# A change to a kernel

A Trainium2 kernel in raw Bass for eight cores. Each change is traced through the code before it is run; then its result is given, and at the end why.

## The inputs

From the reference program:

~~~python
kernel_name = 'mk_seq_preln_d1_jaxref_1024_432f44'
def setup_inputs(seed: int = 0):
    np.random.seed(seed)
    _w = jnp.asarray
    def _L0_attn_setup():
        import jax, jax.numpy as jnp
        import numpy as np
        B, T, D = (4, 4096, 1024)
        def _rmsnorm(y, w):
            return y * jax.lax.rsqrt(jnp.mean(y * y, axis=-1, keepdims=True) + 1e-06) * w
        key = jax.random.key(seed)
        ks = jax.random.split(key, 6)
        std = np.sqrt(2.0 / D).astype(np.float32)
        return {'x': jax.random.normal(ks[0], (B, T, D), dtype=jnp.float32), 'Wr': jax.random.normal(ks[1], (D, D), dtype=jnp.float32) * std, 'Wk': jax.random.normal(ks[2], (D, D), dtype=jnp.float32) * std, 'Wv': jax.random.normal(ks[3], (D, D), dtype=jnp.float32) * std, 'Wo': jax.random.normal(ks[4], (D, D), dtype=jnp.float32) * std, 'decay': jnp.ones((D,), dtype=jnp.float32) * 0.99, 'ln_w': jnp.ones((D,), dtype=jnp.float32)}
    _L0_attn_in = _L0_attn_setup()
    def _L0_ffn_setup():
        import jax, jax.numpy as jnp
        import numpy as np
        ALPHA = 1.0
        key = jax.random.key(seed)
        ks = jax.random.split(key, 7)
        B, S, IN, OUT = (8, 8192, 1024, 1024)
        RANK, DDIM, UDIM = (4, 100, 50)
        return {'hidden_states': jax.random.normal(ks[0], (B, S, IN), dtype=jnp.float32), 'W': jax.random.normal(ks[1], (OUT, IN), dtype=jnp.float32) * 0.02, 'b': jax.random.normal(ks[2], (OUT,), dtype=jnp.float32) * 0.02, 'lora_down': jax.random.normal(ks[3], (RANK, DDIM), dtype=jnp.float32) * 0.1, 'lora_up': jax.random.normal(ks[4], (UDIM, RANK), dtype=jnp.float32) * 0.1, 'down_aux': jax.random.normal(ks[5], (DDIM, IN), dtype=jnp.float32) * 0.03, 'up_aux': jax.random.normal(ks[6], (OUT, UDIM), dtype=jnp.float32) * 0.03}
    _L0_ffn_in = _L0_ffn_setup()
    _d = {
        "L0_attn_x": _L0_attn_in["x"],
        "L0_attn_Wr": _L0_attn_in["Wr"],
        "L0_attn_Wk": _L0_attn_in["Wk"],
        "L0_attn_Wv": _L0_attn_in["Wv"],
        "L0_attn_Wo": _L0_attn_in["Wo"],
        "L0_attn_decay": _L0_attn_in["decay"],
        "L0_attn_ln_w": _L0_attn_in["ln_w"],
        "L0_ffn_W": _L0_ffn_in["W"],
        "L0_ffn_b": _L0_ffn_in["b"],
        "L0_ffn_lora_down": _L0_ffn_in["lora_down"],
        "L0_ffn_lora_up": _L0_ffn_in["lora_up"],
        "L0_ffn_down_aux": _L0_ffn_in["down_aux"],
        "L0_ffn_up_aux": _L0_ffn_in["up_aux"],
    }
    _x0 = _d["L0_attn_x"]
    _d["L0_attn_x"] = jax.random.normal(jax.random.fold_in(jax.random.key(seed), 1), (4, 4096, 1024), dtype=_x0.dtype)
    del _x0
    return _d
~~~

## The kernel

This version passes the check below. Parts that the changes do not touch are left out, as marked.

~~~python
import numpy as np
import contextlib
import ml_dtypes
import concourse.bass as bass
import concourse.mybir as mybir
from concourse.bass_utils import run_bass_kernel_spmd
F32 = mybir.dt.float32
BF16 = mybir.dt.bfloat16
AF = mybir.ActivationFunctionType
ALU = mybir.AluOpType
B, T, D = 4, 4096, 1024
HALF = 2048
LN_CAP = 23.025850929940457
NP, NO, NG = 16, 32, 16
def build_nc():
# ... lines 16 to 18 left out
    x_own = dram("x_own", [HALF, D])
    x_pre = dram("x_pre", [HALF, D])
# ... lines 21 to 31 left out
    id_h = nc.dram_tensor("ident", [128, 128], BF16, kind="ExternalInput").ap()
    out_h = dram("out", [HALF, D], kind="ExternalOutput")
    with contextlib.ExitStack() as stk:
        def sb(name, shape, dtype):
            return stk.enter_context(nc.sbuf_tensor(name, shape, dtype))
        def sem(name):
            return stk.enter_context(nc.semaphore(name))
        WK = sb("WK", [128, 8192], BF16)
        WV = sb("WV", [128, 8192], BF16)
        WR = sb("WR", [128, 8192], BF16)
        WO = sb("WO", [128, 8192], BF16)
# ... lines 43 to 49 stand in the diff
        XR = [sb(f"XR{k}", [128, D], F32) for k in range(2)]
        ET = [sb(f"ET{k}", [128, 1024], F32) for k in range(2)]
        KP = sb("KP", [128, 1024], F32)
        STA = [sb(f"STA{k}", [128, 512], F32) for k in range(2)]
        TH = [sb(f"TH{k}", [128, 512], F32) for k in range(2)]
        iota = sb("iota", [128, 1024], F32)
# ... lines 56 to 61 stand in the diff
        lnd = sb("lnd", [128, 8], F32)
        nld = sb("nld", [128, 8], F32)
        cE = sb("cE", [128, 8], F32)
        tb = sb("tb", [128, 4], F32)
        bpre = sb("bpre", [128, 16], F32)
        bown = sb("bown", [128, 32], F32)
        acc = sb("acc", [128, 16], F32)
        carry = sb("carry", [128, 8], F32)
        kc_ = sb("kconst", [128, 4], F32)
        bn = sb("bn", [128, 4 * 12], F32)
        mv = sb("mv", [128, 48 * 2], F32)
# ... lines 73 to 80 left out
        PS = stk.enter_context(nc.psum_tensor("PS", [128, 8 * 512], F32))
        da = yT[0:100, 4096:5120]
        m1 = yT[0:4, 5120:6144]
        uaT = yT[0:50, 6144:7168]
        m2 = yT[0:50, 7168:8192]
        d_cst = sem("d_cst")
        d_x = [sem(f"d_x{k}") for k in range(8)]
        d_wk = [sem(f"d_wk{k}") for k in range(8)]
        d_wv = [sem(f"d_wv{k}") for k in range(8)]
        d_wr = [sem(f"d_wr{k}") for k in range(8)]
        d_wf = [sem(f"d_wf{k}") for k in range(2)]
        d_wo = [sem(f"d_wo{k}") for k in range(2)]
# ... lines 93 to 105 stand in the diff
        v_bn2, v_mv2, v_ve2 = sem("v_bn2"), sem("v_mv2"), sem("v_ve2")
        v_sq = sem("v_sq")
        v_uk, v_uv = sem("v_uk"), sem("v_uv")
        v_car = sem("v_car")
        v_st, v_cc, v_y = sem("v_st"), sem("v_cc"), sem("v_y")
        v_ss, v_x1, v_oa, v_out = sem("v_ss"), sem("v_x1"), sem("v_oa"), sem("v_out")
# ... lines 112 to 118 stand in the diff
        g_inv = sem("g_inv")
        block = stk.enter_context(nc.Block())
        def bank(k, n=1):
            return PS[:, k * 512:(k + n) * 512]
        def lnT_chunk(c):
            q, r = (c // 4) % 4, c % 4
# ... lines 125 to 131 stand in the diff
            return yT[:, o:o + 512]
        def y_chunk(g, m):
            o = ((g // 4) % 2) * 4096 + m * 512 + (g % 4) * 128
            return yT[:, o:o + 128]
        def x_tile(c):
            if c < 8:
                return (XT + X1 + XR)[c]
            return XT[(c - 8) % 3]
        def x_sem(c):
            if c < 8:
                return d_x[c], 16
            return d_x[(c - 8) % 3], 16 * ((c - 8) // 3 + 2)
# ... lines 144 to 156 stand in the diff
        def kp_own(i):
            return KP[:, (i % 2) * 512:(i % 2 + 1) * 512]
# ... lines 159 to 254 stand in the diff
                    ins = e.matmul(psum[:, h * 256:(h + 1) * 256],
                                   W[:, m * 1024 + kc * 128:m * 1024 + (kc + 1) * 128],
                                   lnT[:, o:o + 256], start=(kc == 0), stop=(kc == 7))
                return ins
            def proj(psum, W, m, q):
                for kc in range(8):
                    o = (q % 4) * 4096 + kc * 512
                    ins = e.matmul(psum, W[:, m * 1024 + kc * 128:
                                           m * 1024 + (kc + 1) * 128],
                                   lnT[:, o:o + 512], start=(kc == 0), stop=(kc == 7))
                return ins
            def k_bank(n):
# ... lines 267 to 295 stand in the diff
            proj(bank(3), WK, 1, 1).then_inc(p_k, 1)
            proj(bank(7), WV, 1, 1).then_inc(p_v, 1)
            for n in range(2, NP):
                blk, m = n // 8, n % 8
                if n < 8:
                    e.wait_ge(d_wk[m], 16)
                if n == 8:
                    block_ready(2)
                e.wait_ge(v_uk, n - 1)
                proj(bank(k_bank(n)), WK, m, 2 * blk)
                if n == 8:
                    for c in turns_of(n):
                        turn(c)
                    e.wait_ge(v_uv, n)
                    proj(bank(v_bank(n)), WV, m, 2 * blk)
                    block_ready(3)
                proj(bank(k_bank(n) + 1), WK, m, 2 * blk + 1).then_inc(p_k, 1)
                if n < 8:
                    e.wait_ge(d_wv[m], 16)
                if n != 8:
                    for c in turns_of(n):
                        turn(c)
                    e.wait_ge(v_uv, 1 if n == 2 else n)
                    proj(bank(v_bank(n)), WV, m, 2 * blk)
                proj(bank(v_bank(n) + 1), WV, m, 2 * blk + 1).then_inc(p_v, 1)
            def low_rank(k):
                pair = 2 if k % 2 == 0 else 4
                if k == 0:
                    e.wait_ge(v_uk, 16)
                    e.wait_ge(d_lora, 64)
                elif k == 1:
                    e.wait_ge(v_uv, 16)
                    e.wait_ge(v_m, 1)
                elif k == 2:
                    e.wait_ge(v_m, 2)
                else:
                    e.wait_ge(v_m, k - 1)
                for j in range(2):
                    cols = slice(j * 512, (j + 1) * 512)
                    if k == 0:
                        ins = e.matmul(bank(pair + j)[0:4, :], ldT[:], da[:, cols],
                                       start=True, stop=True)
                    elif k == 1:
                        ins = e.matmul(bank(pair + j)[0:50, :], luT[:], m1[:, cols],
                                       start=True, stop=True)
                    else:
                        kc = k - 2
                        ins = e.matmul(bank(pair + j),
                                       m2[:, kc * 128:(kc + 1) * 128],
                                       uaT[:, cols], start=True, stop=True)
# ... lines 346 to 356 stand in the diff
                if g == 0:
                    e.wait_ge(g_wo, 8)
                    e.wait_ge(v_m, 10)
                elif g == 13:
                    e.wait_ge(v_uv, 16 + NO)
                elif g >= 14:
                    e.wait_ge(v_x1, g - 1)
                else:
                    e.wait_ge(v_x1, g)
                o = o_bank(g)
                for m in range(8):
                    for j in range(2):
                        ins = e.matmul(bank(o + j), y_chunk(g, m),
                                       WO[:, m * 1024 + j * 512:
                                          m * 1024 + (j + 1) * 512],
# ... lines 372 to 402 stand in the diff
                if b == 0:
                    e.wait_ge(d_wr[m], 16)
                if i >= 1:
                    e.wait_ge(a_th, i)
                proj(bank(0), WR, m, 4 + b).then_inc(p_r, 1)
                if b == 0:
                    for k in ((0,), (1,), (2,), (3,), (4,), (5,), (6, 7), (8, 9))[m]:
# ... lines 410 to 430 stand in the diff
            def stats(c):
                s, n = x_sem(c)
                e.wait_ge(s, n)
                o = (c % 4) * 12
                x = x_tile(c)
                if c >= 4:
                    e.wait_ge(v_mv, c - 3)
                e.bn_stats(bn[:, o:o + 6], x[:, 0:512]).then_inc(v_bn, 1)
                e.bn_stats(bn[:, o + 6:o + 12], x[:, 512:1024]).then_inc(v_bn, 1)
                e.wait_ge(v_bn, 2 * c + 2)
                e.bn_aggr(mv[:, 2 * c:2 * c + 2], bn[:, o:o + 12]).then_inc(v_mv, 1)
                e.wait_ge(v_mv, c + 1)
                e.tensor_scalar_add(ve[:, c:c + 1], mv[:, 2 * c + 1:2 * c + 2], 1e-5
# ... lines 444 to 449 stand in the diff
            e.tensor_scalar_add(e8[:], e8[:], 1.0).then_inc(v_pro, 1)
            e.wait_ge(v_pro, 1)
            e.reciprocal(dec[:], e8[:]).then_inc(v_pro, 1)
            e.wait_ge(v_pro, 2)
            e.tensor_scalar_max(dec[:], dec[:], 1e-7).then_inc(v_pro, 1)
            for b in range(4):
                e.tensor_scalar_add(tb[:, b:b + 1], cst[:, 17:18], 512.0 * b
                                    ).then_inc(v_pro, 1)
            for c in range(5, 8):
                stats(c)
            e.wait_ge(a_pro, 2)
# ... lines 461 to 464 left out
            for b in range(4):
                e.tensor_scalar(bown[:, 8 * b:8 * b + 8], lnd[:], tb[:, b:b + 1],
                                LN_CAP, ALU.mult, ALU.add).then_inc(v_pro, 1)
            for n in range(NP):
# ... lines 469 to 475 left out
                e.scalar_tensor_tensor(KP[:], ET[n % 2][:], cE[:, m:m + 1],
                                       bank(2 * (n % 2), 2), ALU.min, ALU.mult
                                       ).then_inc(v_uk, 1)
                stats(8 + n)
                e.wait_ge(p_v, n + 1)
                e.wait_ge(v_uk, n + 1)
                e.scalar_tensor_tensor(KP[:], KP[:], 1.0, bank(6 if n == 1 else 4, 2),
                                       ALU.mult, ALU.mult,
# ... lines 484 to 487 left out
            e.tensor_scalar(carry[:], carry[:], cst[:, 16:17], None, ALU.mult
                            ).then_inc(v_car, 1)
            def low_rank(k):
                pair = 2 if k % 2 == 0 else 4
                e.wait_ge(p_m, k + 1)
                if k == 0:
                    e.tensor_copy(m1, bank(pair, 2)[0:4, :]).then_inc(v_m, 1)
                elif k == 1:
                    e.tensor_copy(m2, bank(pair, 2)[0:50, :]).then_inc(v_m, 1)
                else:
                    kc = k - 2
                    e.wait_ge(d_wf[kc % 2], 16 * (kc // 2 + 1))
                    e.tensor_tensor(WF[:, kc * 1024:(kc + 1) * 1024],
                                    wf_stage[kc % 2][:], bank(pair, 2), ALU.add
                                    ).then_inc(v_m, 1)
            def gate(i):
                b, m = i // 8, i % 8
                e.wait_ge(a_th, i + 1)
                e.wait_ge(v_st, i + 1)
                if b >= 2:
                    e.wait_ge(p_o, 4 * (b - 1))
                e.scalar_tensor_tensor(y_tile(b, m), TH[i % 2][:], 1.0,
                                       STA[i % 2][:], ALU.add, ALU.mult
                                       ).then_inc(v_y, 1)
                e.tensor_copy(carry[:, m:m + 1], STA[i % 2][:, 511:512]
                              ).then_inc(v_cc, 1)
            def sum_squares(g):
                e.wait_ge(p_s, g + 1)
# ... lines 516 to 522 stand in the diff
                e.tensor_scalar(sqe[:, g:g + 1], ssq[:, g:g + 1], 1.0 / 1024.0, 4e-6,
                                ALU.mult, ALU.add).then_inc(v_sq, 1)
# ... lines 525 to 536 stand in the diff
                e.bn_stats(bn[:, o:o + 6], x1[:, 0:512]).then_inc(v_bn2, 1)
                e.bn_stats(bn[:, o + 6:o + 12], x1[:, 512:1024]).then_inc(v_bn2, 1)
                e.wait_ge(v_bn2, 2 * g + 2)
                e.bn_aggr(mv[:, 64 + 2 * g:66 + 2 * g], bn[:, o:o + 12]
                          ).then_inc(v_mv2, 1)
                e.wait_ge(v_mv2, g + 1)
# ... lines 543 to 557 stand in the diff
                e.wait_ge(p_k, 16 + i + 1)
                e.wait_ge(a_e, 16 + i + 1)
                e.scalar_tensor_tensor(kp_own(i), e_own(i), 1.0, bank(6),
                                       ALU.min, ALU.mult).then_inc(v_uk, 1)
                if i > done:
                    gate(done)
                    done += 1
                e.wait_ge(p_v, 16 + i + 1)
                e.wait_ge(v_uk, 16 + i + 1)
                e.tensor_tensor(kp_own(i), kp_own(i), bank(7), ALU.mult
                                ).then_inc(v_uv, 1)
                e.wait_ge(v_uv, 16 + i + 1)
                if b == 0:
                    e.wait_ge(v_car, 2)
                else:
                    e.wait_ge(v_cc, i - 7)
                e.tensor_tensor_scan(out=STA[i % 2][:],
                                     data0=dec[:, m:m + 1].to_broadcast([128, 512]),
                                     data1=kp_own(i), initial=carry[:, m:m + 1],
                                     op0=ALU.mult, op1=ALU.add).then_inc(v_st, 1)
# ... lines 578 to 624 stand in the diff
                e.activation(out=lnc_of(c)[:], in_=x_tile(c)[:], func=AF.Identity,
                             bias=nb[:, c:c + 1], scale=rs[:, c:c + 1]
                             ).then_inc(a_ap, 1)
# ... lines 628 to 634 stand in the diff
            def decay_prefix(n):
                blk, m = n // 8, n % 8
                if n >= 2:
                    e.wait_ge(v_uk, n - 1)
                e.activation(out=ET[n % 2][:], in_=iota[:], func=AF.Exp,
                             scale=nld[:, m:m + 1],
                             bias=bpre[:, n:n + 1]).then_inc(a_e, 1)
            def decay_own(i):
                m = i % 8
                if i < 4:
                    e.wait_ge(v_uk, 15 + i // 2)
                else:
                    e.wait_ge(v_uk, 16 + i - 3)
                e.activation(out=e_own(i), in_=iota[:, 0:512], func=AF.Exp,
                             scale=lnd[:, m:m + 1],
                             bias=bown[:, i:i + 1]).then_inc(a_e, 1)
            def tanh(i):
                e.wait_ge(p_r, i + 1)
                if i >= 2:
                    e.wait_ge(v_y, i - 1)
                e.activation(out=TH[i % 2][:], in_=bank(0), func=AF.Tanh, scale=0.5
# ... lines 656 to 675 stand in the diff
                    e.activation(out=e8[:], in_=cst[:, 0:8], func=AF.Exp, scale=-1.0
                                 ).then_inc(a_pro, 1)
                if c == 5:
                    e.wait_ge(v_pro, 3)
                    e.activation(out=lnd[:], in_=dec[:], func=AF.Ln
                                 ).then_inc(a_pro, 1)
                    e.wait_ge(a_pro, 2)
                    e.activation(out=cE[:], in_=lnd[:], func=AF.Exp, scale=2047.0,
                                 bias=kc_[:, 0:1]).then_inc(a_pro, 1)
            evacuate(7)
            e.wait_ge(g_init, 1)
            e.wait_ge(v_pro, 10)
            decay_prefix(0)
            decay_prefix(1)
            for n in range(NP):
# ... lines 691 to 697 stand in the diff
                    for c in turns_of(n):
                        evacuate(c)
            e.wait_ge(v_pro, 14)
            decay_own(0)
# ... lines 702 to 723 stand in the diff
                if c == 0:
                    e.wait_ge(v_kc, 2)
                e.tensor_tensor(rs[:, c:c + 1], ve[:, c:c + 1], kc_[:, 2:3], ALU.pow
                                ).then_inc(g_rs, 1)
                e.wait_ge(g_rs, c + 1)
                e.tensor_scalar(nb[:, c:c + 1], mv[:, 2 * c:2 * c + 1],
                                rs[:, c:c + 1], -1.0, ALU.mult, ALU.mult
                                ).then_inc(g_nb, 1)
            def rsqrt_gate(g):
                e.wait_ge(v_sq, g + 1)
                e.tensor_tensor(inv[:, g:g + 1], sqe[:, g:g + 1], kc_[:, 2:3], ALU.pow
                                ).then_inc(g_inv, 1)
            def rsqrt_second(g):
                c = 32 + g
                e.wait_ge(v_ve2, g + 1)
                e.tensor_tensor(rs[:, c:c + 1], ve[:, c:c + 1], kc_[:, 2:3], ALU.pow
                                ).then_inc(g_rs2, 1)
                e.wait_ge(g_rs2, g + 1)
                e.tensor_scalar(nb[:, c:c + 1], mv[:, 2 * c:2 * c + 1],
                                rs[:, c:c + 1], -1.0, ALU.mult, ALU.mult
                                ).then_inc(g_nb2, 1)
# ... lines 745 to 750 stand in the diff
            weights(WK, Wk_h, 1, d_wk)
            rsqrt_first(1)
            weights(WV, Wv_h, 1, d_wv)
            rsqrt_first(2)
            e.iota(iota[:], pattern=[[1, 1024]], base=0, channel_multiplier=0,
                   allow_small_or_imprecise_dtypes=True).then_inc(g_init, 1)
            for m in range(2, 7):
                rsqrt_first(m + 1)
                weights(WK, Wk_h, m, d_wk)
                weights(WV, Wv_h, m, d_wv)
            weights(WK, Wk_h, 7, d_wk)
            weights(WV, Wv_h, 7, d_wv)
            def wf_load(kc):
                if kc >= 2:
                    e.wait_ge(v_m, 2 + kc - 1)
# ... lines 766 to 776 left out
            e.wait_ge(a_ap, 8)
            for c in range(8, 24):
                rsqrt_first(c)
                if 14 <= c < 22:
                    weights(WR, Wr_h, c - 14, d_wr)
                if 15 <= c < 23:
                    wo_load(c - 15)
                if c >= 16:
                    kc = c - 16
                    e.wait_ge(d_wo[kc % 2], 16 * (kc // 2 + 1))
                    if kc == 0:
                        e.wait_ge(d_cst, 16)
                    e.tensor_scalar(WO[:, kc * 1024:(kc + 1) * 1024],
                                    wo_stage[kc % 2][:], cst[:, 8 + kc:9 + kc], None,
                                    ALU.mult).then_inc(g_wo, 1)
# ... lines 792 to 812 stand in the diff
        block.scalar(scalar_program)
        block.gpsimd(gpsimd_program)
    return nc
_nc_cache = None
def kernel(**inputs):
    global _nc_cache
    def arr(name):
        return np.ascontiguousarray(np.asarray(inputs[name], dtype=np.float32))
    def by_feature(w):
        return np.ascontiguousarray(
# ... lines 823 to 826 left out
    shared = {
# ... lines 828 to 837 left out
        "ident": np.eye(128, dtype=ml_dtypes.bfloat16),
# ... lines 839 to 841 left out
    if _nc_cache is None:
# ... lines 843 to 845 left out
    for cid in range(8):
# ... lines 847 to 852 left out
        in_maps.append(dict(
            shared, cst=cst,
            x_own=np.ascontiguousarray(x[b, h * HALF:(h + 1) * HALF]),
            x_pre=np.ascontiguousarray(x[b, 0:HALF])))
# ... lines 857 to 862 left out
~~~

## The check

Each version is built for the chip and then run in the instruction-level simulator with its race detector on. The run must end, and the outputs must be finite and agree with the reference within bounds. A version can fail by a data race, a semaphore race, a deadlock, NaN or inf, wrong values, a read of memory that it has not written, or a refusal by the build. The simulator fills memory that was never written with NaN and refuses most reads of bytes that still belong to an earlier tile.

## Change 1, to the kernel above

~~~diff
--- before.py
+++ after.py
@@ -43,7 +43,7 @@
         WF = sb("WF", [128, 8192], BF16)
         lnT = sb("lnT", [128, 4 * 8 * 512], BF16)
         yT = sb("yT", [128, 2 * 8 * 512], BF16)
-        ln2T = sb("ln2T", [128, 3 * 8 * 128], BF16)
+        ln2T = sb("ln2T", [128, 2 * 8 * 128], BF16)
         lnc = [sb(f"lnc{k}", [128, D], BF16) for k in range(4)]
         XT = [sb(f"XT{k}", [128, D], F32) for k in range(3)]
         X1 = [sb(f"X1_{k}", [128, D], F32) for k in range(3)]
@@ -56,6 +56,7 @@
         bb = sb("bb", [128, D], F32)
         ident = sb("ident_t", [128, 128], BF16)
         junk = sb("junk", [128, 128], F32)
+        warm = sb("warm", [128, 512], BF16)
         cst = sb("cst_t", [128, 24], F32)
         e8 = sb("e8", [128, 8], F32)
         dec = sb("dec", [128, 8], F32)
@@ -93,13 +94,11 @@
         d_lora = sem("d_lora")
         d_bb = sem("d_bb")
         d_id = sem("d_id")
-        d_T = [sem(f"d_T{k}") for k in range(4)]
-        d_T2 = [sem(f"d_T2_{k}") for k in range(3)]
-        d_xr = [sem(f"d_xr{k}") for k in range(2)]
-        d_st = [sem(f"d_st{k}") for k in range(3)]
+        d_xr = [sem(f"d_xr{k}") for k in range(4)]
+        d_st = [sem(f"d_st{k}") for k in range(5)]
         p_k, p_v, p_r = sem("p_k"), sem("p_v"), sem("p_r")
         p_s, p_o, p_f, p_m = sem("p_s"), sem("p_o"), sem("p_f"), sem("p_m")
-        p_t = sem("p_t")
+        p_t, p_t2 = sem("p_t"), sem("p_t2")
         v_pro = sem("v_pro")
         v_kc = sem("v_kc")
         v_bn, v_mv, v_ve = sem("v_bn"), sem("v_mv"), sem("v_ve")
@@ -112,7 +111,8 @@
         v_m = sem("v_m")
         a_pro = sem("a_pro")
         a_e, a_th = sem("a_e"), sem("a_th")
-        a_ap, a_ev, a_ap2 = sem("a_ap"), sem("a_ev"), sem("a_ap2")
+        a_ap, a_ev = sem("a_ap"), sem("a_ev")
+        a_ap2, a_ev2 = sem("a_ap2"), sem("a_ev2")
         g_init = sem("g_init")
         g_wo = sem("g_wo")
         g_rs, g_nb, g_rs2, g_nb2 = sem("g_rs"), sem("g_nb"), sem("g_rs2"), sem("g_nb2")
@@ -125,7 +125,7 @@
             v = lnT[:, q * 4096:(q + 1) * 4096].rearrange("p (k t) -> p k t", k=8)
             return v[:, :, r * 128:(r + 1) * 128]
         def ln2T_chunk(g):
-            s = g % 3
+            s = g % 2
             return ln2T[:, s * 1024:(s + 1) * 1024].rearrange("p (k t) -> p k t", k=8)
         def y_tile(b, m):
             o = (b % 2) * 4096 + m * 512
@@ -144,13 +144,15 @@
         def lnc_of(c):
             return lnc[c % 4] if c < 24 else lnc[c % 2]
         def turn_bank(c):
-            k = (1, 5, 3, 7)[c % 4] if c < 8 else 6 + c % 2
-            return PS[:, k * 512:(k + 1) * 512].bitcast(BF16)
+            k = (1, 5, 3, 7)[c % 4] if c < 8 else 6 + c % 2 if c < 23 else 1
+            return bank(k).bitcast(BF16)
         def turns_of(n):
             return {3: (8, 9), 4: (10,), 5: (11,), 6: (12,), 7: (13, 14), 8: (15,),
-                    9: (16,), 10: (17,), 11: (18,), 12: (19,)}.get(n, ())
-        def d_T_count(c):
-            return 16 * (c // 4 - 4)
+                    }.get(n, (7 + n,) if n > 8 else ())
+        def own_chunk(i):
+            if i == 0:
+                return 23
+            return 24 + i // 2 if i < 16 and i % 2 == 1 else None
         def e_own(i):
             s = i % 4
             return ET[s // 2][:, (s % 2) * 512:(s % 2 + 1) * 512]
@@ -159,96 +161,106 @@
         def o_bank(g):
             return 6 if g in (13, 15) else 2
         def f_bank(g):
-            return 0 if g == 14 else 4
+            return {13: 2, 15: 6}.get(g, 4)
+        def sq_place(g):
+            return bank(4 if g <= 12 else 0)[:, 0:128]
+        def x1_of(g):
+            return {14: XT[2], 15: KP}.get(g, X1[g % 3])
+        def xr_of(g):
+            return XT[g - 14] if g >= 14 else XR[g % 2]
+        def xr_sem(g):
+            return (d_xr[g - 12], 16) if g >= 14 else (d_xr[g % 2], 16 * (g // 2 + 1))
+        def st_sem(g):
+            return d_st[g - 11] if g >= 14 else d_st[g % 3]
         wf_stage = (X1[0], X1[1])
         wo_stage = (X1[2], XR[1])
         def sync_program(e):
-            def transpose_chunk(c):
-                e.wait_ge(a_ap, c + 1)
-                if c >= 24:
-                    e.wait_ge(d_T[c % 4], d_T_count(c - 4))
-                e.wait_ge(p_v, 8 if c < 24 else 16)
-                e.dma_start_transpose(lnT_chunk(c), lnc_of(c)[:]
-                                      ).then_inc(d_T[c % 4], 16)
-            def transpose_second(g):
-                e.wait_ge(a_ap2, g + 1)
-                if g >= 3:
-                    e.wait_ge(p_f, g - 2)
-                    e.wait_ge(d_T2[g % 3], 16 * (g // 3))
-                e.dma_start_transpose(ln2T_chunk(g), lnc[2 + g % 2][:]
-                                      ).then_inc(d_T2[g % 3], 16)
+            def x_load(c):
+                src = x_pre if c < 16 else x_own
+                r = c % 16
+                e.dma_start(out=x_tile(c)[:], in_=src[r * 128:(r + 1) * 128, :]
+                            ).then_inc(x_sem(c)[0], 16)
+            def x_next(c):
+                e.wait_ge(a_ap, c - 3 if c < 11 else c - 2)
+                x_load(c)
             def residual(g):
-                if g == 0:
-                    e.wait_ge(a_ap, 7)
-                elif g == 1:
+                if g == 1:
                     e.wait_ge(g_wo, 8)
-                else:
+                elif 2 <= g < 14:
                     e.wait_ge(v_x1, g - 1)
-                e.dma_start(out=XR[g % 2][:], in_=x_own[g * 128:(g + 1) * 128, :]
-                            ).then_inc(d_xr[g % 2], 16)
+                elif g >= 14:
+                    e.wait_ge(a_ap, 32)
+                e.dma_start(out=xr_of(g)[:], in_=x_own[g * 128:(g + 1) * 128, :]
+                            ).then_inc(xr_sem(g)[0], 16)
             def store(g):
                 e.wait_ge(v_out, g + 1)
-                e.dma_start(out=out_h[g * 128:(g + 1) * 128, :], in_=X1[g % 3][:]
-                            ).then_inc(d_st[g % 3], 16)
-            def x_load(c):
-                e.dma_start(out=x_tile(c)[:], in_=x_pre[c * 128:(c + 1) * 128, :]
-                            ).then_inc(x_sem(c)[0], 16)
+                e.dma_start(out=out_h[g * 128:(g + 1) * 128, :], in_=x1_of(g)[:]
+                            ).then_inc(st_sem(g), 16)
             e.dma_start(out=cst[:], in_=cst_h).then_inc(d_cst, 16)
             x_load(0)
             e.dma_start(out=ident[:], in_=id_h).then_inc(d_id, 16)
             x_load(2)
+            e.wait_ge(d_x[0], 16)
             x_load(4)
+            e.wait_ge(d_x[2], 16)
             x_load(6)
-            for c in range(8, 11):
-                e.wait_ge(a_ap, c - 3)
-                x_load(c)
-            for c in range(20, 24):
-                transpose_chunk(c)
+            for c in range(8, 28):
+                x_next(c)
             residual(0)
-            for k in range(4):
-                transpose_chunk(24 + k)
+            x_next(28)
             residual(1)
+            for c in range(29, 32):
+                x_next(c)
             for g in range(12):
-                if g < 4:
-                    transpose_chunk(28 + g)
                 residual(g + 2)
-                transpose_second(g)
                 if g >= 1:
                     store(g - 1)
-            transpose_second(12)
-            store(11)
-            residual(14)
-            transpose_second(13)
-            residual(15)
-            transpose_second(14)
-            store(12)
-            transpose_second(15)
-            store(13)
-            store(14)
-            store(15)
-            e.wait_ge(d_st[0], 16 * 6)
+                if g in (6, 7):
+                    residual(g + 8)
+            for g in range(11, 15):
+                store(g)
+            for j in range(2):
+                cols = slice(j * 512, (j + 1) * 512)
+                e.wait_ge(v_out, 16 + j)
+                e.dma_start(out=out_h[15 * 128:16 * 128, cols], in_=x1_of(15)[:, cols]
+                            ).then_inc(st_sem(15), 16)
+            e.wait_ge(d_st[0], 16 * 5)
             e.wait_ge(d_st[1], 16 * 5)
-            e.wait_ge(d_st[2], 16 * 5)
+            e.wait_ge(d_st[2], 16 * 4)
+            e.wait_ge(d_st[3], 16)
+            e.wait_ge(d_st[4], 32)
         def tensor_program(e):
             def block_ready(q):
-                if q < 5:
-                    e.wait_ge(a_ev, 4 * q + 4)
-                else:
-                    for r in range(4):
-                        e.wait_ge(d_T[r], d_T_count(4 * q + r))
+                e.wait_ge(a_ev, 4 * q + 4)
             def turn(c):
                 e.wait_ge(a_ap, c + 1)
                 if c == 0:
                     e.wait_ge(d_id, 16)
                 if 4 <= c < 8:
                     e.wait_ge(a_ev, c - 3)
-                elif c >= 8:
+                elif 8 <= c < 23:
                     e.wait_ge(v_uv, 2)
                     e.wait_ge(a_ev, c - 1)
+                elif c == 23:
+                    e.wait_ge(v_uk, 16)
+                else:
+                    e.wait_ge(a_ev, c)
+                    if c >= 29:
+                        e.wait_ge(a_ev2, c - 29)
                 for k in range(8):
                     ins = e.transpose(turn_bank(c)[:, k * 128:(k + 1) * 128],
                                       lnc_of(c)[:, k * 128:(k + 1) * 128], ident[:])
                 ins.then_inc(p_t, 1)
+            def turn_second(g):
+                e.wait_ge(a_ap2, g + 1)
+                e.wait_ge(a_ev, min(29 + g, 32))
+                if g >= 1:
+                    e.wait_ge(a_ev2, g)
+                src = lnc[2 + g % 2]
+                for k in range(8):
+                    ins = e.transpose(bank(1).bitcast(BF16)[:, k * 128:(k + 1) * 128],
+                                      src[:, k * 128:(k + 1) * 128], ident[:])
+                ins.then_inc(p_t2, 1)
             def proj_half(psum, W, m, q, h):
                 for kc in range(8):
                     o = (q % 4) * 4096 + kc * 512 + h * 256
@@ -267,29 +279,32 @@
                 return 2 * (n % 2)
             def v_bank(n):
                 return 6 if n == 1 else 4
+            e.wait_ge(v_kc, 3)
+            for _ in range(24):
+                e.matmul(bank(0), warm[:, 0:128], warm[:], start=True, stop=True)
             turn(0)
             turn(1)
+            turn(2)
             e.wait_ge(a_ev, 2)
             e.wait_ge(d_wk[0], 16)
             proj_half(bank(0), WK, 0, 0, 0)
             e.wait_ge(d_wv[0], 16)
             proj_half(bank(4), WV, 0, 0, 0)
-            turn(2)
             turn(3)
+            turn(4)
             e.wait_ge(a_ev, 4)
             proj_half(bank(0), WK, 0, 0, 1)
             proj_half(bank(4), WV, 0, 0, 1)
-            turn(4)
+            turn(5)
             e.wait_ge(d_wk[1], 16)
             proj(bank(2), WK, 1, 0)
-            turn(5)
+            turn(6)
             e.wait_ge(d_wv[1], 16)
             proj(bank(6), WV, 1, 0)
+            turn(7)
             e.wait_ge(a_ev, 6)
             proj_half(bank(1), WK, 0, 1, 0)
-            turn(6)
             proj_half(bank(5), WV, 0, 1, 0)
-            turn(7)
             e.wait_ge(a_ev, 8)
             proj_half(bank(1), WK, 0, 1, 1).then_inc(p_k, 1)
             proj_half(bank(5), WV, 0, 1, 1).then_inc(p_v, 1)
@@ -346,11 +361,15 @@
                 ins.then_inc(p_m, 1)
             def squares(g):
                 e.wait_ge(v_y, 8 * (g // 4) + 8)
-                if g >= 1:
+                if g == 0:
+                    e.wait_ge(v_m, 10)
+                elif 2 <= g <= 12:
+                    e.wait_ge(v_oa, g - 1)
+                elif g >= 13:
+                    e.wait_ge(a_th, NO)
                     e.wait_ge(v_ss, g)
-                out = bank(1)[:, (g % 4) * 128:(g % 4 + 1) * 128]
                 for m in range(8):
-                    ins = e.matmul(out, y_chunk(g, m), y_chunk(g, m),
+                    ins = e.matmul(sq_place(g), y_chunk(g, m), y_chunk(g, m),
                                    start=(m == 0), stop=(m == 7))
                 ins.then_inc(p_s, 1)
             def out_proj(g):
@@ -372,31 +391,40 @@
                                        start=(m == 0), stop=(m == 7))
                 ins.then_inc(p_o, 1)
             def ffn(g):
-                e.wait_ge(d_T2[g % 3], 16 * (g // 3 + 1))
-                if g == 14:
-                    e.wait_ge(a_th, NO)
-                    e.wait_ge(v_ss, 16)
-                elif g == 15:
-                    e.wait_ge(v_oa, 14)
+                e.wait_ge(a_ev2, g + 1)
+                if g in (13, 15):
+                    e.wait_ge(v_x1, g + 1 if g == 15 else 15)
+                elif g == 14:
+                    e.wait_ge(v_oa, 13)
                 elif g >= 1:
                     e.wait_ge(v_oa, g)
+                if g <= 11:
+                    e.wait_ge(v_ss, g + 2)
                 o = f_bank(g)
-                s = g % 3
-                for m in range(8):
+                def product(m, j):
+                    return e.matmul(bank(o + j), ln2T_chunk(g)[:, m, :],
+                                    WF[:, m * 1024 + j * 512:m * 1024 + (j + 1) * 512],
+                                    start=(m == 0), stop=(m == 7))
+                if g < 15:
+                    for m in range(8):
+                        product(m, 0)
+                        ins = product(m, 1)
+                    ins.then_inc(p_f, 1)
+                else:
                     for j in range(2):
-                        ins = e.matmul(bank(o + j),
-                                       ln2T[:, s * 1024 + m * 128:
-                                            s * 1024 + (m + 1) * 128],
-                                       WF[:, m * 1024 + j * 512:
-                                          m * 1024 + (j + 1) * 512],
-                                       start=(m == 0), stop=(m == 7))
-                ins.then_inc(p_f, 1)
+                        for m in range(8):
+                            ins = product(m, j)
+                        ins.then_inc(p_f, 1)
             for i in range(NO):
                 b, m = i // 8, i % 8
                 if m == 0:
                     block_ready(4 + b)
                 e.wait_ge(v_uk, 16 + i)
+                if i == 0:
+                    e.wait_ge(a_ev, 23)
                 proj(bank(6), WK, m, 4 + b).then_inc(p_k, 1)
+                if own_chunk(i) is not None:
+                    turn(own_chunk(i))
                 if i >= 1:
                     e.wait_ge(v_uv, 16 + i)
                 proj(bank(7), WV, m, 4 + b).then_inc(p_v, 1)
@@ -410,21 +438,28 @@
                         low_rank(k)
                 elif m % 2 == 1:
                     g = (b - 1) * 4 + m // 2
+                    if g >= 1:
+                        turn_second(g - 1)
                     squares(g)
                     out_proj(g)
                     if g >= 1:
                         ffn(g - 1)
             squares(12)
             out_proj(12)
-            ffn(11)
+            turn_second(11)
             squares(13)
             out_proj(13)
+            ffn(11)
             squares(14)
             out_proj(14)
-            ffn(12)
+            turn_second(12)
             squares(15)
             out_proj(15)
+            turn_second(13)
+            ffn(12)
+            turn_second(14)
             ffn(13)
+            turn_second(15)
             ffn(14)
             ffn(15)
         def vector_program(e):
@@ -444,6 +479,7 @@
                                     ).then_inc(v_ve, 1)
             e.memset(kc_[:, 0:1], LN_CAP).then_inc(v_kc, 1)
             e.memset(kc_[:, 2:3], -0.5).then_inc(v_kc, 1)
+            e.memset(warm[:], 0.0).then_inc(v_kc, 1)
             for c in range(5):
                 stats(c)
             e.wait_ge(a_pro, 1)
@@ -516,7 +552,7 @@
                 if g == 0:
                     e.wait_ge(d_id, 16)
                 e.scalar_tensor_tensor(
-                    junk[:], bank(1)[:, (g % 4) * 128:(g % 4 + 1) * 128], 1.0,
+                    junk[:], sq_place(g), 1.0,
                     ident[:], ALU.mult, ALU.mult,
                     accum_out=ssq[:, g:g + 1]).then_inc(v_ss, 1)
                 e.wait_ge(v_ss, g + 1)
@@ -525,12 +561,13 @@
             def residual(g):
                 e.wait_ge(p_o, g + 1)
                 e.wait_ge(g_inv, g + 1)
-                e.wait_ge(d_xr[g % 2], 16 * (g // 2 + 1))
-                if g >= 3:
+                s, n = xr_sem(g)
+                e.wait_ge(s, n)
+                if 3 <= g < 14:
                     e.wait_ge(d_st[g % 3], 16 * (g // 3))
-                x1 = X1[g % 3]
+                x1 = x1_of(g)
                 e.scalar_tensor_tensor(x1[:], bank(o_bank(g), 2), inv[:, g:g + 1],
-                                       XR[g % 2][:], ALU.mult, ALU.add
+                                       xr_of(g)[:], ALU.mult, ALU.add
                                        ).then_inc(v_x1, 1)
                 o = (g % 4) * 12
                 e.wait_ge(v_x1, g + 1)
@@ -543,15 +580,25 @@
                 e.tensor_scalar_add(ve[:, 32 + g:33 + g], mv[:, 65 + 2 * g:66 + 2 * g],
                                     1e-5).then_inc(v_ve2, 1)
             def finish(g):
-                x1 = X1[g % 3]
+                x1 = x1_of(g)
                 e.wait_ge(p_f, g + 1)
                 e.wait_ge(a_ap2, g + 1)
                 e.tensor_tensor(x1[:], x1[:], bank(f_bank(g), 2), ALU.add
                                 ).then_inc(v_oa, 1)
-                e.wait_ge(v_oa, g + 1)
+                e.wait_ge(v_oa, g + 1 if g < 14 else 16)
                 if g == 0:
                     e.wait_ge(d_bb, 16)
                 e.tensor_tensor(x1[:], x1[:], bb[:], ALU.add).then_inc(v_out, 1)
+            def finish_last():
+                x1 = x1_of(15)
+                e.wait_ge(a_ap2, 16)
+                e.tensor_tensor(x1[:], x1[:], bb[:], ALU.add).then_inc(v_oa, 1)
+                finish(14)
+                for j in range(2):
+                    cols = slice(j * 512, (j + 1) * 512)
+                    e.wait_ge(p_f, 16 + j)
+                    e.tensor_tensor(x1[:, cols], x1[:, cols], bank(f_bank(15) + j),
+                                    ALU.add).then_inc(v_out, 1)
             done = 0
             for i in range(NO):
                 b, m = i // 8, i % 8
@@ -578,47 +625,35 @@
                 if b == 0:
                     for k in ((0,), (1,), (2,), (3,), (4,), (5,), (6, 7), (8, 9))[m]:
                         low_rank(k)
-                    if m % 2 == 1:
-                        stats(24 + m // 2)
-                elif m % 2 == 1:
+                if b <= 1 and m % 2 == 0:
+                    stats(24 + i // 2)
+                if b >= 1 and m % 2 == 1:
                     g = (b - 1) * 4 + m // 2
                     sum_squares(g)
                     gate(done)
                     done += 1
-                    if b == 1:
-                        stats(28 + m // 2)
                     residual(g)
                     if g >= 1:
                         finish(g - 1)
             sum_squares(12)
             residual(12)
-            finish(11)
             sum_squares(13)
             residual(13)
+            finish(11)
             sum_squares(14)
             residual(14)
-            finish(12)
             sum_squares(15)
             residual(15)
+            finish(12)
             finish(13)
-            finish(14)
-            finish(15)
+            finish_last()
         def scalar_program(e):
             def x_load(c):
-                if c >= 11:
-                    e.wait_ge(a_ap, c - 2)
-                src = x_pre if c < 16 else x_own
-                r = c % 16
-                e.dma_start(out=x_tile(c)[:], in_=src[r * 128:(r + 1) * 128, :]
+                e.dma_start(out=x_tile(c)[:], in_=x_pre[c * 128:(c + 1) * 128, :]
                             ).then_inc(x_sem(c)[0], 16)
             def staging_free(c):
-                if c < 4:
-                    return
-                p = c - 4 if c < 26 else c - 2
-                if p < 20:
-                    e.wait_ge(p_t, p + 1)
-                else:
-                    e.wait_ge(d_T[p % 4], d_T_count(p))
+                if c >= 4:
+                    e.wait_ge(p_t, c - 3 if c < 26 else c - 1)
             def normalise(c):
                 e.wait_ge(g_nb, c + 1)
                 staging_free(c)
@@ -628,7 +663,7 @@
             def evacuate(c):
                 e.wait_ge(p_t, c + 1)
                 if c >= 16:
-                    e.wait_ge(p_v, 8)
+                    e.wait_ge(p_v, 8 if c < 24 else 16)
                 e.activation(out=lnT_chunk(c),
                              in_=turn_bank(c).rearrange("p (k t) -> p k t", k=8),
                              func=AF.Copy).then_inc(a_ev, 1)
@@ -656,20 +691,33 @@
                              ).then_inc(a_th, 1)
             def normalise_second(g):
                 e.wait_ge(g_nb2, g + 1)
-                if g >= 2:
-                    e.wait_ge(d_T2[(g - 2) % 3], 16 * ((g - 2) // 3 + 1))
+                if g < 2:
+                    e.wait_ge(p_t, 23 + g)
+                else:
+                    e.wait_ge(p_t2, g - 1)
                 k = 32 + g
-                e.activation(out=lnc[2 + g % 2][:], in_=X1[g % 3][:],
+                e.activation(out=lnc[2 + g % 2][:], in_=x1_of(g)[:],
                              func=AF.Identity, bias=nb[:, k:k + 1],
                              scale=rs[:, k:k + 1]).then_inc(a_ap2, 1)
-            for c in (1, 3, 5, 7):
-                x_load(c)
+            def evacuate_second(g):
+                e.wait_ge(p_t2, g + 1)
+                if g >= 2:
+                    e.wait_ge(p_f, g - 1)
+                e.activation(out=ln2T_chunk(g),
+                             in_=bank(1).bitcast(BF16).rearrange("p (k t) -> p k t", k=8),
+                             func=AF.Copy).then_inc(a_ev2, 1)
+            x_load(1)
+            x_load(3)
             e.wait_ge(v_kc, 1)
             e.activation(out=kc_[:, 1:2], in_=kc_[:, 0:1], func=AF.Exp
                          )
+            e.wait_ge(d_x[1], 16)
+            x_load(5)
             normalise(0)
             for c in range(1, 8):
                 normalise(c)
+                if c == 1:
+                    x_load(7)
                 evacuate(c - 1)
                 if c == 2:
                     e.wait_ge(d_cst, 16)
@@ -691,7 +739,6 @@
                 if n == 8:
                     evacuate(15)
                 normalise(8 + n)
-                x_load(11 + n)
                 if n + 2 < NP:
                     decay_prefix(n + 2)
                 if n != 8:
@@ -702,22 +749,27 @@
             decay_own(1)
             for i in range(NO):
                 b, m = i // 8, i % 8
+                if own_chunk(i) is not None:
+                    evacuate(own_chunk(i))
                 tanh(i)
+                if m % 2 == 1 and i >= 11:
+                    evacuate_second((b - 1) * 4 + m // 2 - 1)
+                if m % 2 == 0 and i >= 10:
+                    normalise_second((i - 10) // 2)
                 if i + 2 < NO:
                     decay_own(i + 2)
-                if b == 0 and m % 2 == 1:
-                    c = 24 + m // 2
-                    normalise(c)
-                    x_load(c + 3)
-                elif m % 2 == 1:
-                    g = (b - 1) * 4 + m // 2
-                    if b == 1:
-                        normalise(28 + g)
-                        if g == 0:
-                            x_load(31)
-                    normalise_second(g)
-            for g in range(12, 16):
-                normalise_second(g)
+                if b <= 1 and m % 2 == 0:
+                    normalise(24 + i // 2)
+            normalise_second(11)
+            evacuate_second(11)
+            normalise_second(12)
+            normalise_second(13)
+            evacuate_second(12)
+            evacuate_second(13)
+            normalise_second(14)
+            evacuate_second(14)
+            normalise_second(15)
+            evacuate_second(15)
         def gpsimd_program(e):
             def rsqrt_first(c):
                 e.wait_ge(v_ve, c + 1)
@@ -745,6 +797,7 @@
             def weights(dst, src, m, s):
                 e.dma_start(out=dst[:, m * 1024:(m + 1) * 1024], in_=src[m]
                             ).then_inc(s[m], 16)
+            e.wait_ge(d_x[0], 16)
             weights(WK, Wk_h, 0, d_wk)
             weights(WV, Wv_h, 0, d_wv)
             rsqrt_first(0)
@@ -792,21 +845,22 @@
             wf_load(0)
             wf_load(1)
             e.dma_start(out=bb[:], in_=b_h.broadcast_to((128, D))).then_inc(d_bb, 16)
+            rsqrt_first(24)
+            rsqrt_first(25)
             wf_load(2)
-            rsqrt_first(24)
             wf_load(3)
+            rsqrt_first(26)
             wf_load(4)
-            rsqrt_first(25)
             wf_load(5)
+            rsqrt_first(27)
             wf_load(6)
-            rsqrt_first(26)
             wf_load(7)
-            rsqrt_first(27)
+            rsqrt_first(28)
             for g in range(16):
                 rsqrt_gate(g)
-                if g < 4:
-                    rsqrt_first(28 + g)
                 rsqrt_second(g)
+                if g < 3:
+                    rsqrt_first(29 + g)
         block.sync(sync_program)
         block.tensor(tensor_program)
         block.vector(vector_program)
~~~

### Trace

1. The hunks in order.
 - `ln2T` goes from 3 slots to 2, and `warm` is new.
 - Semaphores: `d_T`, `d_T2` go; `d_xr` becomes 4, `d_st` 5; `p_t2`, `a_ev2` are new.
 - `turn_bank` gives bank 1 for c >= 23; `turns_of` runs to chunk 22; `own_chunk` is new.
 - Helpers `f_bank`, `sq_place`, `x1_of`, `xr_of`, `xr_sem`, `st_sem`.
 - Sync: DMA transposes go, all x loads from 11 on move here, stores and final waits change.
 - Tensor: `turn` extended, `turn_second` added, warm matmuls, reordered prologue, new `squares`/`ffn` waits, reordered tail.
 - Vector: `warm` memset, `stats(24..31)` at even i, `finish_last`.
 - Scalar: `evacuate` for all chunks, `evacuate_second`, reordered `normalise_second`.
 - GpSimd: a first wait on `d_x[0]`, reordered `rsqrt_first`.

2. Warm matmuls. `e.memset(warm[:], 0.0).then_inc(v_kc, 1)` is the third `v_kc` increment and PE has `e.wait_ge(v_kc, 3)`, so `warm` is written before it is read. The operands are bf16, 128 columns stationary and 512 moving, output one bank. Bank 0 is next written by PE's own `proj_half(bank(0), ...)` with `start=(kc == 0)`. Closed.

3. Does the prologue stall? PE turns 0, 1, 2 need `a_ap` 3. ACT runs normalise(1), `x_load(7)`, evacuate(0), normalise(2), evacuate(1), so `a_ev` 2 is met. turn(4) needs `a_ap` 5 and `a_ev` 1; ACT does normalise(4) before evacuate(3). turn(7) needs `a_ap` 8 and `a_ev` 4; normalise(7) waits `p_t` 4, already met. `a_ev` 8 follows. Banks: turn(6) in bank 3 waits `a_ev` 3, turn(7) in bank 7 waits `a_ev` 4, and banks 1, 5 take projections only after `a_ev` 6. No stall.

4. x loads and residual slots. `x_next(11)` waits `a_ap` 9, the reader of chunk 8 in XT[0]; `x_next(31)` waits `a_ap` 29, chunk 28 in XT[2]. XT[0], XT[1], XT[2] last hold chunks 29, 30, 31, and `residual(14)` waits `a_ap` 32. The vector write of `x1_of(14)` = XT[2] comes after `d_xr[2]`, whose DMA followed that wait. KP as x1 of 15 follows gate(31), which waited `v_st` 32. Store counts: rows 0 to 13 split 5, 5, 4, matching 80, 80, 64; `d_st[4]` takes two increments and is waited at 32. Closed.

5. Chunks 16 to 22. Turn c in bank 6 or 7 waits `a_ev` c-1, which covers chunk c-2 in the same bank. At i=0 `e.wait_ge(a_ev, 23)` covers chunk 22 in bank 6 before the K projection. `evacuate(16..23)` waits `p_v` 8 before it writes slots 0 and 1; 24 to 31 wait `p_v` 16 before slots 2 and 3. turn(23) in bank 1 waits `v_uk` 16, the last prefix K read. Closed.

6. GpSimd order at i=0 to 8. rsqrt_first(25) needs stats(25) at vector i=2; `wf_load(2)` then waits `v_m` 3, set at i=2, and is needed at i=4. rsqrt_first(26) needs stats(26) at i=4, after low_rank(4), whose stage 2 is already loaded. rsqrt_first(27) needs i=6, where low_rank(6) and (7) use loads 4 and 5, both before it. rsqrt_first(28) needs i=8, before gate 0 at i=9. No cycle.

7. Bank 1 with both kinds of turns. `own_chunk(i)` returns `24 + i // 2` for odd i below 16: i=9 gives 28, i=11 gives 29, i=13 gives 30, i=15 gives 31. In PE, `turn_second(g - 1)` stands under `elif m % 2 == 1` with `g = (b - 1) * 4 + m // 2`. At i=9, g=0 and none is issued. At i=11, g=1 gives turn_second(0), in the same trip as turn(29).
 PE order at i=11: K projection, turn(29) into bank 1, V projection, WR projection, turn_second(0) into bank 1. Question: what makes turn_second(0) wait until ACT has read chunk 29 from bank 1?

8. The waits of turn_second(0) are `a_ap2` >= 1 and `e.wait_ge(a_ev, min(29 + g, 32))`, which is 29. evacuate(c) brings `a_ev` to c+1, so 29 means chunk 28 is evacuated; chunk 29 needs 30. Waits between the two turns on PE: `v_uv` 27, which vector meets at i=10; `a_th` 11, which is tanh(10); `a_ap2` 1. ACT order is i=10: tanh(10), normalise_second(0) (`(10 - 10) // 2` = 0), decay_own(12), normalise(29); i=11: evacuate(29), tanh(11), evacuate_second(0). All of those producers come before evacuate(29) in ACT or do not depend on it. evacuate(29) itself waits `p_t` 30, set by turn(29), so no wait PE passed earlier can cover it.

9. So evacuate(29), an ACT read of bank 1, and turn_second(0), a PE write of the same bytes, are ordered by nothing. The Trainium skill's PSUM page states that TensorE writing while ScalarE reads the same bank and quadrant raises a collision and that the reader gets wrong data. The same gap recurs: turn_second(1) at i=13 waits 30 where chunk 30 needs 31, and turn_second(2) at i=15 waits 31 where chunk 31 needs 32. From g=3 the value 32 is right. Two projections of eight 512-column matmuls lie between, so the read may in practice finish in time, but that is no ordering.

10. The reverse direction closes: turn(30) waits `a_ev2` 1 and turn(31) waits `a_ev2` 2, so a second turn is evacuated before the next first turn.

11. squares(1) into bank 4 has no wait of its own for that bank's reader, but turn_second(0)'s `a_ap2` 1 follows `g_nb2`, `v_ve2` and so sum_squares(0). squares(2) waits `v_oa` 1, the read of ffn(0); ffn(g) waits `v_ss` g+2 before it overwrites squares(g+1). squares(13) in bank 0 waits `a_th` 32. ffn(13) in bank 2 waits `v_x1` 15, ffn(15) in bank 6 waits `v_x1` 16. Closed.

12. `ln2T` with 2 slots: evacuate_second(g) waits `p_f` g-1, which is ffn(g-2), the slot's reader. `lnc[2]`, `lnc[3]`: normalise_second(0) waits `p_t` 23, chunk 22; (1) waits 24, chunk 23; later ones wait `p_t2` g-1. The tail: ffn(11) precedes turn_second(12), and evacuate_second(13) waits `p_f` 12, ffn(11). No cycle.

13. Weighing. Buffers, counts and deadlock checks close. The one fault is the off-by-one in turn_second for g = 0, 1, 2, present on every schedule as a missing order whatever the timing. The forecast is a race report on PSUM bank 1, first between evacuate(29) and turn_second(0).

Verdict before the run: it fails with a data race (chance of passing: 6 in 100).

### Result

The version failed with a data race.

~~~text
PsumBankConflict: PSUM bank conflict (core 0): Activation READ(PS) and the earlier PE WRITE(PS) both use PSUM bank 1, partitions 0-31, and nothing orders them: the earlier instruction is PE instruction #1143 and engine Activation is only synchronized with PE instructions through #1124.
Prior Instruction I-1507 :  PE Matmult out=[dt.bfloat16@PS_set+1280:[[8192, 128], [1, 128]]] in=[dt.bfloat16@ident_t_set:[[128, 128], [1, 128]], dt.bfloat16@lnc2_set+256:[[1024, 128], [1, 128]]] start_tensor_calc=True stop_tensor_calc=True is_transpose=True tile_size=(128, 128) tile_position=(0, 0) 
Current Instruction I-4401 : ACT Activation out=[dt.bfloat16@lnT_set+12416:[[16384, 128], [512, 8], [1, 128]]] in=[dt.bfloat16@PS_set+1024:[[8192, 128], [1, 1024]], 0, 1, 0] func=ActivationFunctionType.Copy  update:S[a_ev]++1
~~~

## Trying a fix

Steps 8 and 9 found it. The read into `lnT_set+12416` is evacuate(29); the write from `lnc2_set+256`, PE #1143 at the latest, is turn_second(0), block k=2. `min(29 + g, 32)` must become `min(30 + g, 32)`, which corrects g = 0, 1 and 2 together.

~~~diff
--- before.py
+++ after.py
@@ -254,5 +254,5 @@
             def turn_second(g):
                 e.wait_ge(a_ap2, g + 1)
-                e.wait_ge(a_ev, min(29 + g, 32))
+                e.wait_ge(a_ev, min(30 + g, 32))
                 if g >= 1:
                     e.wait_ge(a_ev2, g)
~~~

The waits become 30, 31 and 32 for g = 0, 1, 2, covering chunks 29, 30 and 31. Each evacuation stands in ACT before evacuate_second of the same trip and waits only for a turn and for `p_v` 16, both from work that PE has already issued, so no cycle arises. No buffer or count changes. The remaining risk is a second fault hidden behind the first; the other bank, slot and tail orders recount cleanly. Chance of passing: 90 in 100.

The patched version passed the check.

The run confirms that waits of 30, 31 and 32 pass the check without a deadlock; the patched version was not run on a chip. The patch cures the fault and keeps the whole change. It gives up only the overlap of the first three second turns with the evacuations they must follow. "PE #1143 at the latest" is loose reading: the message names #1143 as the earlier instruction itself.

## Why change 1 failed

The deciding rule comes from the code and from the Trainium skill's PSUM page: accesses by two engines to one bank and quadrant must be ordered by a semaphore, and evacuate(c) raises `a_ev` to c+1. Before the change neither side of this pair used PSUM: chunks 24 to 31 and the second transposes were all transposed by DMA from SBUF, into `lnT` and `ln2T`.

A chip is exposed too. By that page an overlapping TensorE write and ScalarE read raises `PSUM_COLLISION` and corrupts the read; a later read would take the second transpose's data. Whether the sixteen matmuls leave time is not run.

The trace in hindsight. The forecast of a race was right. Steps 7 to 9 decided it, and they hold. The message shows the gap at g=0. The same gap at g=1 and g=2, named in step 9, is not in the printed message; the patched version closes all three together, and no run tested either of the later two alone.

To carry over. When a new PSUM user joins a bank that another stream of writes still visits, compute the count each wait needs (here the index plus one of the last read that must have finished) for every trip in which both streams visit it, not only for the first one that looks covered.
